# A change to a kernel

A Trainium2 kernel in raw Bass. Each change is traced through the code before it is run; then its result is given, and at the end why.

## The inputs

From the reference program:

~~~python
kernel_name = 'mk_seq_preln_d1_jaxref_r8_60f580'
_drawn_inputs = setup_inputs
def setup_inputs(seed: int=0):
    np.random.seed(seed)
    _w = jnp.asarray
    def _L0_attn_setup():
        import jax, jax.numpy as jnp
        import numpy as np
        DIM = 128
        H = 16
        HD = DIM // H
        BS = 64
        SPARSITY = 0.95
        SCALE = HD ** (-0.5)
        key = jax.random.key(seed)
        k1, k2, k3 = jax.random.split(key, 3)
        B, N = (2, 256)
        x = jax.random.normal(k1, (B, N, DIM), jnp.float32)
        qkv_w = jax.random.normal(k2, (3 * DIM, DIM), jnp.float32) * DIM ** (-0.5)
        proj_w = jax.random.normal(k3, (DIM, DIM), jnp.float32) * DIM ** (-0.5)
        proj_b = jnp.zeros((DIM,), jnp.float32)
        return {'x': x, 'qkv_w': qkv_w, 'proj_w': proj_w, 'proj_b': proj_b}
    _L0_attn_in = _L0_attn_setup()
    def _L0_ffn_setup():
        import jax, jax.numpy as jnp
        import numpy as np
        B, S, D, H, E, K = (4, 256, 128, 512, 4, 2)
        key = jax.random.key(seed)
        ks = jax.random.split(key, 7)
        s1 = 1.0 / np.sqrt(D)
        s2 = 1.0 / np.sqrt(H)
        return {'x': jax.random.normal(ks[0], (B, S, D), jnp.float32), 'w1': jax.random.uniform(ks[1], (E, D, H), jnp.float32, -s1, s1), 'b1': jax.random.uniform(ks[2], (E, H), jnp.float32, -s1, s1), 'w2': jax.random.uniform(ks[3], (E, H, D), jnp.float32, -s2, s2), 'b2': jax.random.uniform(ks[4], (E, D), jnp.float32, -s2, s2), 'wr': jax.random.uniform(ks[5], (D, E), jnp.float32, -s1, s1), 'br': jax.random.uniform(ks[6], (E,), jnp.float32, -s1, s1)}
    _L0_ffn_in = _L0_ffn_setup()
    _d = {'L0_attn_x': _L0_attn_in['x'], 'L0_attn_qkv_w': _L0_attn_in['qkv_w'], 'L0_attn_proj_w': _L0_attn_in['proj_w'], 'L0_attn_proj_b': _L0_attn_in['proj_b'], 'L0_ffn_w1': _L0_ffn_in['w1'], 'L0_ffn_b1': _L0_ffn_in['b1'], 'L0_ffn_w2': _L0_ffn_in['w2'], 'L0_ffn_b2': _L0_ffn_in['b2'], 'L0_ffn_wr': _L0_ffn_in['wr'], 'L0_ffn_br': _L0_ffn_in['br']}
    _x0 = _d['L0_attn_x']
    _d['L0_attn_x'] = jax.random.normal(jax.random.fold_in(jax.random.key(seed), 1), (16, 512, 128), dtype=_x0.dtype)
    del _x0
    return _d
def setup_inputs(seed=0):
    import zlib
    import numpy as np
    out = dict(_drawn_inputs(seed))
    spreads = {'L0_attn_proj_b': (0.0, 0.1)}
    factors = {}
    for name, (base, spread) in spreads.items():
        noise = np.random.default_rng([zlib.crc32(name.encode()), seed]).standard_normal(out[name].shape)
        drawn = base * np.exp(spread * noise) if base else spread * noise
        out[name] = jnp.asarray(drawn.astype(out[name].dtype))
    for name, factor in factors.items():
        out[name] = (out[name] * factor).astype(out[name].dtype)
    return out
~~~

## The kernel

This version passes the check below. Parts that the changes do not touch are left out, as marked.

~~~python
from contextlib import ExitStack
import numpy as np
import concourse.bass as bass
from concourse import mybir
F32 = mybir.dt.float32
F32R = mybir.dt.float32r
BF16 = mybir.dt.bfloat16
U32 = mybir.dt.uint32
U16 = mybir.dt.uint16
ALU = mybir.AluOpType
ACT = mybir.ActivationFunctionType
AXX = mybir.AxisListType.X
P = 128
B, N, D = 16, 512, 128
H = 16
HD = D // H
BS = 64
M = N // BS
T = N // P
SCALE = HD ** -0.5
EPS = 1e-5
E, HID = 4, 512
C = HID // P
QUADS = 4
HQ = H // QUADS
HH = H // 2
HALF = M // 2
KEYS = 2 * BS
# ... lines 29 to 32 left out
ROW = 3 * BS
FAR = 1e30
VW = 32
UP_SPREAD = 3 * C + 1
class Bank:
    def __init__(self, full, free):
        self.full, self.free, self.at = full, free, {}
    def next(self, *use):
        self.at[use] = len(self.at) + 1
        return self.at[use] - 1
# ... lines 43 to 48 left out
def layer(nc, x, wqkv_t, wproj_t, proj_b, w1, b1_t, w2, b2, wr, br, ident, head_sum,
          head_one, block_rank, row_mine, row_base, expert_before, expert_rows, own_block, head_mask,
          query_rows, key_rows, out):
    with ExitStack() as ctx:
        def sb(name, shape, dt=F32):
            return ctx.enter_context(nc.sbuf_tensor(name, shape, dt))
# ... lines 55 to 60 left out
        wproj = sb("wproj", [P, D])
# ... lines 62 to 67 left out
        idn = sb("idn", [P, P])
# ... lines 69 to 74 left out
        neg_half = sb("neg_half", [P, T])
# ... lines 76 to 78 left out
        mT = sb("mT", [P, E])
        NX, N2, NG = 3, 3, E
        xs = [sb(f"xs{i}", [P, T, D]) for i in range(NX)]
        x2 = [sb(f"x2{i}", [P, T, D]) for i in range(N2)]
        stats = sb("stats", [P, T, 6])
        mv = sb("mv", [P, T, 2])
        veps = sb("veps", [P, T])
        rstd = sb("rstd", [P, T])
# ... lines 87 to 93 left out
        vals = [sb(f"vals{i}", [P, M, KEYS]) for i in range(2)]
# ... lines 95 to 102 left out
        crank = sb("crank", [P, M])
# ... lines 104 to 116 stand in the diff
        mv2 = sb("mv2", [P, T, 2])
        veps2 = sb("veps2", [P, T])
        rstd2 = sb("rstd2", [P, T])
# ... lines 120 to 124 left out
        level, before = sb("level", [P, T, E, E]), sb("before", [P, T, E, E])
# ... lines 126 to 135 left out
        own = sb("own", [P, M, M])
        hmask = sb("hmask", [P, H])
        gmax, gsumr = sb("gmax", [P, 1]), sb("gsumr", [P, 1])
        hid = sb("hid", [P, E * C, N])
        w1_landing = hid[:, 0:E, :]
        b2s, cexp, mexp = (hid[0:E, 3 * E, n * D:(n + 1) * D] for n in range(3))
        gq, gk, gqh, gbh, gp, gpT, gv, gatt = (hid[:, n, :] for n in range(8))
        gv, gatt = (r.rearrange("p (t d) -> p t d", d=D) for r in (gv, gatt))
        gbh = gbh[0:M * M, :]
        qrows, krows, gbias = hid[0:M * M, 8, :], hid[0:M * M, 9, :], hid[0:M * M, 11, 0:P]
# ... lines 146 to 152 left out
        o_ps = ps("o_ps", [P, HQ, P])
        v_ps = ps("v_ps", [P, N])
        a_ps = ps("a_ps", [P, N])
        y_ps = ps("y_ps", [P, N])
# ... lines 157 to 164 left out
        bank_a, bank_v, bank_y = (Bank(sem(f"{n}_full"), sem(f"{n}_free")) for n in "avy")
        banks = {"a": (bank_a, a_ps), "v": (bank_v, v_ps), "y": (bank_y, y_ps)}
        dve_set, bias_hidden, bias_mask, experts_added, w1_copied, w1_split = (
            sem(n) for n in ("dve_set", "bias_hidden", "bias_mask", "experts_added", "w1_copied", "w1_split"))
        constant_out = sem("constant_out")
        mean_done, rstd_done, xpb_done, xn_done, xnhi_done = (
            sem(n) for n in ("mean_done", "rstd_done", "xpb_done", "xn_done", "xnhi_done"))
# ... lines 172 to 174 left out
        scored, blockmaxed, shifted, exped, weighted_done = (
            sem(n) for n in ("scored", "blockmaxed", "shifted", "exped", "weighted_done"))
        o_copied, o_turned, att_done, k_high = sem("o_copied"), sem("o_turned"), sem("att_done"), sem("k_high")
        mean2_done, rstd2_done, xn2_done, split_hi, split_lo = (
            sem(n) for n in ("mean2_done", "rstd2_done", "xn2_done", "split_hi", "split_lo"))
        logits_less, gexp_done, up_full, gelued = (
            sem(n) for n in ("logits_less", "gexp_done", "up_full", "gelued"))
# ... lines 182 to 188 stand in the diff
            return k % C if k < UP_SPREAD else 2 + k % 2
# ... lines 190 to 204 left out
        stages = (2, 3, 4, 5)
# ... lines 206 to 211 left out
        def heads_of(ap):
            return ap.rearrange("p (h o) -> p h o", o=1)
        def block_ap(ap):
# ... lines 215 to 220 stand in the diff
                pe.matmul(dst, left_hi, right_lo, start=False, stop=False)
                return pe.matmul(dst, left_lo, right_hi, start=False, stop=True)
            def columns(b, use, src):
                was = bank_a.next(use, b)
                if was:
                    pe.wait_ge(bank_a.free, was)
# ... lines 227 to 229 left out
            def a_columns(b):
                pe.wait_ge(xn_done, b + 1)
                columns(b, "xnT", xn)
# ... lines 233 to 240 left out
            def a_products(b):
                was = bank_a.next("products", b)
                pe.wait_ge(bank_a.free, was)
                pe.wait_ge(qk_done, b + 1)
                pe.matmul(a_ps[:, 0:M * M], hsum[:], qk[:].rearrange("p m n -> p (m n)"),
                          start=True, stop=True).then_inc(bank_a.full, 1)
            def scores(b, m):
# ... lines 248 to 254 left out
                if m < 2 and b >= 2:
                    pe.wait_ge(gelued, UPS * (b - 2) + (UP_SPREAD if m == 0 else UPS))
                elif u >= 2:
                    pe.wait_ge(exped, u - 1)
                for g in range(QUADS):
                    queries = qdiag[m // HALF][:, g, :, m % HALF * BS:(m % HALF + 1) * BS]
                    ins = pe.matmul(s_ps[i][:, g * HQ * BS:(g + 1) * HQ * BS].rearrange("p (h s) -> p h s", s=BS), keys[j][:, m, g, :],
                                    queries, start=g % 2 == 0, stop=False, skip_group_check=True)
# ... lines 263 to 275 stand in the diff
                pe.wait_ge(bank_v.free, was)
                for k in range(2):
                    ins = pe.transpose(v_ps[:, k * P // 2:(k + 1) * P // 2].bitcast(BF16), rmax[m % 2][:, k, :], idn16[:])
                ins.then_inc(bank_v.full, 1)
            def shift(b, m):
                i = m % 2
                pe.wait_ge(bank_v.free, bank_v.at["max", b, m])
# ... lines 283 to 287 left out
                ins.then_inc(shifted, 1)
# ... lines 289 to 315 stand in the diff
            def c_route(b, tiles):
                if tiles[0] == 0:
                    was = bank_a.next("route", b)
                    pe.wait_ge(bank_a.free, was)
# ... lines 320 to 323 left out
            def c_up(b, k):
                e, c, i = k // C, k % C, up_bank(k)
# ... lines 326 to 333 stand in the diff
                    pe.wait_ge(gelued, UPS * b)
# ... lines 335 to 338 left out
            def c_down(b, n, bank="y"):
                (of, dst), e, c = banks[bank], n // C, n % C
                if c == 0:
                    was = of.next("down", b, e)
# ... lines 343 to 348 left out
            def c_gates(b):
                was = bank_a.next("gate", b)
                pe.wait_ge(gate_done, b + 1)
                pe.wait_ge(bank_a.free, was)
                pe.transpose(a_ps[0:E * T, 0:P], gate[:].rearrange("p e t -> p (e t)"), idn[:]).then_inc(bank_a.full, 1)
# ... lines 354 to 361 left out
            def bias_out():
                was = bank_y.next("bias_out", 0)
# ... lines 364 to 368 left out
                ins.then_inc(bank_y.full, 1)
            def bias_sum():
                was = bank_y.next("bias_sum", 0)
                pe.wait_ge(bank_y.free, was)
# ... lines 373 to 379 stand in the diff
                pe.wait_ge(sel_out[0], 16)
                pe.wait_ge(bank_y.free, len(bank_y.at))
                for _ in range(times):
                    pe.matmul(y_ps[:, 0:3 * D], wqkvhi[:, 0:D], wqkvhi[:], start=True, stop=True)
            def begin(b):
# ... lines 385 to 390 stand in the diff
            project(0, "k", "y")
            project(0, "v", "v")
# ... lines 393 to 398 left out
            project(1, "q")
            a_products(1)
# ... lines 401 to 423 stand in the diff
                    if m in (3, 5, 7):
                        o_columns(b, (m - 3) // 2)
                    if m in (4, 6):
                        o_project(b, (m - 4) // 2)
                    if ahead and m in stages[:3]:
# ... lines 429 to 464 stand in the diff
                for n in range(C * e, C * (e + 1)):
                    c_down(b, n, bank)
# ... lines 467 to 490 left out
        def vector(v):
# ... lines 492 to 504 left out
            def rows(src, m_v, rs, dst, done):
# ... lines 506 to 508 left out
            def a_stats(b):
                v.wait_ge(x_in[b % NX], 16 * times(b, NX))
# ... lines 511 to 517 stand in the diff
                v.wait_ge(xnhi_done, b + 1)
                v.tensor_tensor(xnlo[:], a_ps[:], xnhi[:].bitcast(F32), ALU.subtract).then_inc(bank_a.free, 1)
            def a_q_sum(b):
                v.wait_ge(bank_a.full, bank_a.at["q", b])
                return step(v.tensor_reduce(qsum[:], block_ap(a_ps[:]), AXX, ALU.add))
            def a_q_parts(b):
                if b >= 1:
                    v.wait_ge(q_out, 2 * 16 * b)
                v.wait_ge(dve_step, step(v.tensor_copy(qhi, a_ps[:])))
                v.tensor_tensor(qlo, a_ps[:], qhi.bitcast(F32), ALU.subtract).then_inc(bank_a.free, 1)
            def a_k_low(b):
                kview = block_ap(a_ps[:])
                v.wait_ge(k_high, b + 1)
                total = step(v.tensor_reduce(ksum[:], kview, AXX, ALU.add))
                v.tensor_tensor(stage[:, :, 0, :], kview, stage[:, :, 1, :].bitcast(F32), ALU.subtract).then_inc(bank_a.free, 1)
                return total
# ... lines 534 to 544 left out
            def a_qk(total):
                v.wait_ge(dve_step, total)
                v.tensor_tensor(qk[:], heads_of(qsum[:]).broadcast_to([P, M, M]),
                                ksum[:].rearrange("p (o n) -> p o n", o=1).broadcast_to([P, M, M]),
                                ALU.mult).then_inc(qk_done, 1)
# ... lines 550 to 574 left out
            def row_max(b, m):
                u = b * M + m
                v.wait_ge(bank_v.full, bank_v.at["max", b, m])
                if u >= 2:
                    v.wait_ge(shifted, u - 1)
                v.tensor_reduce(nmax[m % 2][:].rearrange("h (b c) -> h b c", b=2),
# ... lines 581 to 607 stand in the diff
                v.wait_ge(bank_a.full, bank_a.at["v", min(b + 2, B - 1)])
                if b == B - 1:
                    v.wait_ge(up_full, UPS * b)
                v.tensor_copy(xn2hi[:], xn2T[:]).then_inc(split_hi, 1)
            def c_route(b):
                v.wait_ge(bank_a.full, bank_a.at["route", b])
                v.tensor_tensor(logit[:], a_ps[:, 0:T * E].rearrange("p (t e) -> p t e", e=E),
                                brs[:].rearrange("p (o e) -> p o e", o=1).broadcast_to([P, T, E]), ALU.add).then_inc(bank_a.free, 1)
            def c_logits(b):
# ... lines 617 to 640 left out
            def c_gates_turned(b):
                v.wait_ge(bank_a.full, bank_a.at["gate", b])
                if b >= 1:
                    v.wait_ge(gates_out, 16 * b)
                v.tensor_copy(gateT[:], a_ps[0:E * T, 0:P]).then_inc(bank_a.free, 1)
# ... lines 646 to 668 left out
            def bias_out():
                v.wait_ge(bank_y.full, bank_y.at["bias_out", 0])
                v.tensor_tensor(cexp, y_ps[0:E, 0:D], b2s, ALU.add).then_inc(bank_y.free, 1)
            def bias_sum():
                v.wait_ge(bank_y.full, bank_y.at["bias_sum", 0])
                v.tensor_tensor(mexp, y_ps[0:E, 0:D], cexp, ALU.subtract).then_inc(bank_y.free, 1)
                v.wait_ge(bank_y.free, bank_y.at["bias_sum", 0])
                v.tensor_tensor(mexp, mexp, b2s, ALU.add).then_inc(experts_added, 1)
            v.memset(hone[:], 0.0).then_inc(dve_set, 1)
# ... lines 678 to 687 stand in the diff
            v.tensor_copy(wqkvhi[:], wqkv[:]).then_inc(dve_set, 1)
            v.wait_ge(dve_set, WQKV_HI)
            v.tensor_tensor(wqkvlo[:], wqkv[:], wqkvhi[:].bitcast(F32), ALU.subtract).then_inc(dve_set, 1)
# ... lines 691 to 698 left out
            tied = a_select(0)
            v.tensor_copy(idn16[:], idn[:]).then_inc(dve_set, 1)
# ... lines 701 to 704 left out
            a_qk(total)
            a_q_parts(1)
# ... lines 707 to 721 stand in the diff
                    if m in (4, 6):
                        o_project(b, (m - 4) // 2)
# ... lines 724 to 729 left out
                    if ahead and m == 2:
                        q_total = a_q_sum(b + 1)
                        a_q_parts(b + 1)
                    if ahead and m == 3:
                        k_total = a_k_low(b + 1)
# ... lines 735 to 763 stand in the diff
            c_gated(b - 1, 0)
            c_route(b)
            ranked = c_logits(b)
# ... lines 767 to 781 left out
        def scalar(act):
            def a_columns(b):
                act.wait_ge(bank_a.full, bank_a.at["xnT", b])
                if b >= 3:
                    act.wait_ge(up_full, UPS * (b - 2))
                act.copy(xnhi[:], a_ps[:]).then_inc(xnhi_done, 1)
            def a_v(b, bank="a"):
                of, src = banks[bank]
# ... lines 790 to 793 left out
                act.copy(stage[:, :, 2, :].bitcast(F32), block_ap(src[:])).then_inc(of.free, 1)
            def a_k_high(b):
                act.wait_ge(bank_a.full, bank_a.at["k", b])
                act.wait_ge(table_out, 16 * b)
# ... lines 798 to 807 stand in the diff
                if u >= 2:
                    act.wait_ge(weighted_done, u - 1)
                act.activation(prob[m % 2][:].rearrange("p h s -> p (h s)"), s_ps[m % 2][:], ACT.Exp,
                               scale=SCALE).then_inc(exped, 1)
# ... lines 812 to 826 stand in the diff
                    act.wait_ge(split_hi, b)
                    act.wait_ge(split_lo, b)
                    act.wait_ge(bank_a.full, bank_a.at["route", b - 1])
                act.copy(xn2T[:], a_ps[:]).then_inc(bank_a.free, 1)
            def c_logits(b):
                act.wait_ge(logits_less, b + 1)
                act.activation(gexp[:], gexp[:], ACT.Exp).then_inc(gexp_done, 1)
            def c_up(b, k):
                act.wait_ge(up_full, UPS * b + k + 1)
                if k == 3 * E and b == 0:
                    act.wait_ge(constant_out, 16)
                if k % C == 0 and b >= 1:
                    of = bank_of("down", b - 1, k // C)
                    act.wait_ge(of.full, of.at["down", b - 1, k // C])
                act.activation(hid[:, k, :], up_ps[up_bank(k)], ACT.Gelu, bias=b1s[:, k:k + 1]).then_inc(gelued, 1)
            a_columns(0)
            a_v(0, "v")
            a_columns(1)
            a_v(1, "v")
# ... lines 846 to 882 stand in the diff
            for k in range(UPS):
                c_up(B - 1, k)
        def pool(g):
            inverses = 0
            def inverse(b, m_v, ve, rs, mean_of, done):
# ... lines 888 to 893 left out
            def a_rows(b):
                i = b % NX
                g.wait_ge(xn_done, b + 1)
                g.tensor_tensor(xs[i][:], xs[i][:], projb[:].rearrange("p (o d) -> p o d", o=1).broadcast_to([P, T, D]),
                                ALU.add).then_inc(xpb_done, 1)
# ... lines 899 to 908 left out
            def c_split(b):
                g.wait_ge(split_hi, b + 1)
                g.tensor_tensor(xn2lo[:], xn2T[:], xn2hi[:].bitcast(F32), ALU.subtract).then_inc(split_lo, 1)
# ... lines 912 to 927 left out
            g.wait_ge(dve_set, NEG_HALF)
# ... lines 929 to 932 left out
            a_rows(0)
# ... lines 934 to 959 stand in the diff
                c_sum(b - 1, e)
            for e in range(1, E):
                c_sum(b, e)
        def sync(s):
# ... lines 964 to 970 stand in the diff
                    s.dma_start(dst if isinstance(dst, bass.AP) else dst[:], src).then_inc(arrived, 16)
            def put_table(b, of_k, of_v):
                s.wait_ge(of_k.free, of_k.at["k", b])
# ... lines 974 to 980 stand in the diff
                if b >= 2:
# ... lines 982 to 1016 left out
            def take_values(b):
# ... lines 1018 to 1024 stand in the diff
                take_values(b)
                take_keys(b, 1)
            def store(b):
                of = bank_of("turned", b)
                s.wait_ge(of.free, of.at["turned", b])
                s.dma_start(out[b].rearrange("(t p) d -> p t d", p=P), x2[b % N2][:]).then_inc(out_done[b % N2], 16)
# ... lines 1031 to 1066 left out
            place_q(1, 0)
# ... lines 1068 to 1074 stand in the diff
                if b >= 1 and b + 1 < B:
                    put_q(b + 1)
# ... lines 1077 to 1088 stand in the diff
                        take_gate(b - 1, e)
# ... lines 1090 to 1322 left out
            def inverse(names, m_v, ve, rs):
                g.wait_ge(turn, begins[names[0],])
                g.tensor_scalar(ve[:], m_v[:, :, 1], EPS, None, ALU.add).then_inc(turn, 1)
                g.wait_ge(turn, begins[names[1],])
                g.tensor_tensor(rs[:], ve[:], neg_half[:], ALU.pow).then_inc(turn, 1)
# ... lines 1328 to 1334 left out
        tied = nc.values_load(tieflag[0:1, 0:1], min_val=0, max_val=1)
# ... lines 1336 to 1397 left out
~~~

## The check

Each version is built for the chip and then run in the instruction-level simulator with its race detector on. The run must end, and the outputs must be finite and agree with the reference within bounds. A version can fail by a data race, a semaphore race, a deadlock, NaN or inf, wrong values, a read of memory that it has not written, or a refusal by the build. The simulator fills memory that was never written with NaN and refuses most reads of bytes that still belong to an earlier tile.

## Change 1, to the kernel above

~~~diff
--- before.py
+++ after.py
@@ -104,13 +104,14 @@
         selected = sb("selected", [P, HD * ROW])
         index = [sb(f"index{i}", [P, 1], U32) for i in range(2)]
         ties = sb("ties", [P, B])
-        vaug = [sb(f"vaug{i}", [P, H, VW]) for i in range(2)]
+        vaug = [sb(f"vaug{i}", [P, H, VW]) for i in range(3)]
         rmax = [sb(f"rmax{i}", [P, 2, P], BF16) for i in range(2)]
         idn16 = sb("idn16", [P, P], BF16)
         nmax = [sb(f"nmax{i}", [P, BS], BF16) for i in range(2)]
         prob = [sb(f"prob{i}", [P, H, BS]) for i in range(2)]
         oT = sb("oT", [P, HQ, P])
         rden = sb("rden", [P, H])
+        exp_loaded = sb("exp_loaded", [P, T])
         att = sb("att", [P, H, HD])
         attT = sb("attT", [P, P])
         stats2 = sb("stats2", [P, T, 6])
@@ -182,7 +183,7 @@
         gate_done, gates_out, summed = sem("gate_done"), sem("gates_out"), sem("summed")
         gate_in = [sem(f"gate_in{i}") for i in range(NG)]
         dve_step, tie_most, tie_turned = sem("dve_step"), sem("tie_most"), sem("tie_turned")
-        HONE_ZERO, NEG_HALF, ONES4, VAUG_ZERO, VAUG_ONE, WQKV_HI, WQKV_LO, IDN16 = 1, 2, 3, 7, 9, 10, 11, 12
+        HONE_ZERO, NEG_HALF, ONES4, VAUG_ZERO, VAUG_ONE, WQKV_HI, WQKV_LO, IDN16 = 1, 2, 3, 8, 11, 12, 13, 14
         up_ps = [s_ps[0][:, 0:N], s_ps[0][:, N:], s_ps[1][:, 0:N], s_ps[1][:, N:]]
         UPS = E * C
         def up_bank(k):
@@ -215,6 +216,10 @@
             return ap.rearrange("p (m s) -> p m s", s=BS)
         def bank_of(*use):
             return next(of for of, _ in banks.values() if use in of.at)
+        def home_of(*use):
+            return next(place for place in banks.values() if use in place[0].at)
+        def pair_at(u):
+            return divmod(u // 2, T)
         def tensor(pe):
             def exact(dst, left_hi, left_lo, right_hi, right_lo):
                 pe.matmul(dst, left_hi, right_hi, start=True, stop=False)
@@ -263,13 +268,14 @@
                     if g % 2:
                         ins.then_inc(scored, 1)
             def values(b, m):
-                was = bank_v.next("values", b, m)
+                of, dst = banks["y" if b < 2 else "v"]
+                was = of.next("values", b, m)
                 if was:
-                    pe.wait_ge(bank_v.free, was)
+                    pe.wait_ge(of.free, was)
                 if m == 0:
                     pe.wait_ge(own_v_in[b % 2], 16 * times(b, 2))
                     pe.wait_ge(sel_v_in[b % 2], 16 * times(b, 2))
-                pe.transpose(v_ps[:, 0:P], vals[b % 2][:, m, :], idn[:]).then_inc(bank_v.full, 1)
+                pe.transpose(dst[:, 0:P], vals[b % 2][:, m, :], idn[:]).then_inc(of.full, 1)
             def row_max(b, m):
                 was = bank_v.next("max", b, m)
                 pe.wait_ge(blockmaxed, 2 * (b * M + m) + 2)
@@ -289,27 +295,37 @@
             def weighted(b, m):
                 i, u = m % 2, b * M + m
                 pe.wait_ge(exped, u + 1)
-                pe.wait_ge(bank_v.free, bank_v.at["values", b, m])
+                of = bank_of("values", b, m)
+                pe.wait_ge(of.free, of.at["values", b, m])
                 if i == 0 and u >= 2:
-                    pe.wait_ge(att_done, u // 2)
+                    pe.wait_ge(o_copied if b < 2 else att_done, u // 2)
                 for h in range(H):
                     ins = pe.matmul(o_ps[32 * (h % HQ):32 * (h % HQ) + VW, h // HQ, i * BS:(i + 1) * BS],
-                                    vaug[i][:, h, :], prob[i][:, h, :], start=True, stop=True)
+                                    vaug[u % 3][:, h, :], prob[i][:, h, :], start=True, stop=True)
                 ins.then_inc(weighted_done, 1)
-            def o_rows(b, pair):
+            def o_rows(b, pair, bank=None):
+                dst = o_ps
+                if bank:
+                    of, dst = banks[bank]
+                    dst = dst[:].rearrange("p (a c) -> p a c", c=P)
+                    pe.wait_ge(of.free, of.next("rows", b, pair))
                 pe.wait_ge(o_copied, b * T + pair + 1)
                 for a in range(HQ):
-                    ins = pe.transpose(o_ps[:, a, :], oT[:, a, :], idn[:])
-                ins.then_inc(o_turned, 1)
-            def o_columns(b, pair):
-                was = bank_v.next("att", b, pair)
+                    ins = pe.transpose(dst[:, a, :], oT[:, a, :], idn[:])
+                ins.then_inc(of.full if bank else o_turned, 1)
+            def o_columns(b, pair, bank="v"):
+                of, dst = banks[bank]
+                was = of.next("att", b, pair)
                 pe.wait_ge(att_done, b * T + pair + 1)
-                pe.wait_ge(bank_v.free, was)
-                pe.transpose(v_ps[:, 0:P], att[:].rearrange("p h d -> p (h d)"), idn[:]).then_inc(bank_v.full, 1)
-            def o_project(b, pair):
-                was = bank_v.next("proj", b, pair)
-                pe.wait_ge(bank_v.free, was)
-                pe.matmul(v_ps[:, 0:P], attT[:], wproj[:], start=True, stop=True).then_inc(bank_v.full, 1)
+                pe.wait_ge(of.free, was)
+                pe.transpose(dst[:, 0:P], att[:].rearrange("p h d -> p (h d)"), idn[:]).then_inc(of.full, 1)
+            def o_project(b, pair, bank="v"):
+                of, dst = banks[bank]
+                was = of.next("proj", b, pair)
+                att_of = bank_of("att", b, pair)
+                pe.wait_ge(att_of.free, att_of.at["att", b, pair])
+                pe.wait_ge(of.free, was)
+                pe.matmul(dst[:, 0:P], attT[:], wproj[:], start=True, stop=True).then_inc(of.full, 1)
             def c_columns(b):
                 pe.wait_ge(xn2_done, b + 1)
                 columns(b, "xn2T", xn2)
@@ -326,8 +342,8 @@
                 if k == 0:
                     pe.wait_ge(split_hi, b + 1)
                     pe.wait_ge(split_lo, b + 1)
-                    if b == 0:
-                        pe.wait_ge(w1_split, E)
+                if b == 0 and c == 0:
+                    pe.wait_ge(w1_split, e + 1)
                 if up_before(k) is not None:
                     pe.wait_ge(gelued, UPS * b + up_before(k) + 1)
                 elif b == B - 1:
@@ -373,7 +389,7 @@
                 pe.wait_ge(dve_set, ONES4)
                 pe.matmul(y_ps[0:E, 0:D], ones4[:], cexp, start=True, stop=True).then_inc(bank_y.full, 1)
             def bias_columns():
-                bank_y.next("bias_columns", 0)
+                pe.wait_ge(bank_y.free, bank_y.next("bias_columns", 0))
                 pe.wait_ge(experts_added, 1)
                 pe.transpose(y_ps[:, 0:E], mexp, idn[0:E, 0:E]).then_inc(bank_y.full, 1)
             def keep_busy(times):
@@ -385,6 +401,37 @@
                 scores(b, 0)
                 if b >= 1:
                     values(b, 0)
+            def early(b):
+                for m in range(M):
+                    u, (att_to, rows_to) = b * M + m, (("a", "y"), ("y", "v"))[b]
+                    row_max(b, m)
+                    if m + 1 < M:
+                        scores(b, m + 1)
+                    if m + 1 < M and u >= 1:
+                        values(b, m + 1)
+                    shift(b, m)
+                    if u == 0:
+                        values(b, m)
+                        values(b, m + 1)
+                    if u >= 4 and u % 2 == 0:
+                        o_columns(*pair_at(u - 4), att_to)
+                    if u >= 5 and u % 2:
+                        o_project(*pair_at(u - 5), att_to)
+                    if u >= 3 and u % 2:
+                        o_rows(*pair_at(u - 3), rows_to)
+                    if m >= 1:
+                        weighted(b, m - 1)
+                    if b == 1 and m == 1:
+                        a_columns(b + 1)
+                    if b == 1 and m in stages[:3]:
+                        project(b + 1, "qkv"[stages.index(m)])
+                    if b == 1 and m == stages[3]:
+                        a_products(b + 1)
+                    if b == 1 and m == 6:
+                        c_columns(b - 1)
+                    if b == 1 and m == 7:
+                        c_route(b - 1, range(T))
+                weighted(b, M - 1)
             pe.wait_ge(weights_in, FIRST)
             a_columns(0)
             pe.wait_ge(dve_set, WQKV_LO)
@@ -401,23 +448,45 @@
             keep_busy(10)
             begin(0)
             pe.wait_ge(dve_set, IDN16)
-            for b in range(B):
-                ahead = b >= 1 and b + 1 < B
+            early(0)
+            begin(1)
+            early(1)
+            for k in range(UPS):
+                c_up(0, k)
+                if k == 0:
+                    o_columns(1, T - 2)
+                if k == 1:
+                    o_rows(1, T - 1)
+                    bias_out()
+                if k == 2:
+                    o_project(1, T - 2)
+                if k == 3:
+                    o_columns(1, T - 1)
+                if k == 4:
+                    bias_sum()
+                if k == 5:
+                    o_project(1, T - 1)
+                if k == 6:
+                    c_gates(0)
+                if k == 8:
+                    bias_columns()
+                if k == UP_SPREAD:
+                    begin(2)
+            for b in range(2, B):
+                ahead = b + 1 < B
                 for m in range(M):
-                    if m >= 1 and b >= 2:
+                    if m >= 1:
                         weighted(b, m - 1)
                     row_max(b, m)
-                    if m >= 1 and b < 2:
-                        weighted(b, m - 1)
                     edge = m in (0, M - 1)
-                    if b >= 2 and edge:
+                    if edge:
                         c_down(b - 2, 2 * m)
                     if m + 1 < M:
                         scores(b, m + 1)
                     shift(b, m)
-                    if b >= 1 and m == 0:
+                    if m == 0:
                         c_columns(b - 1)
-                    if b >= 1 and m == 1:
+                    if m == 1:
                         c_route(b - 1, (2, 3))
                     if m in (2, 4, 6):
                         o_rows(b, (m - 2) // 2)
@@ -429,36 +498,30 @@
                         project(b + 1, "qkv"[stages.index(m)])
                     if ahead and m == stages[3]:
                         a_products(b + 1)
-                    if b >= 2 and not edge:
+                    if not edge:
                         c_down(b - 2, 2 * m)
                     if ahead and m == 1:
                         a_columns(b + 1)
-                    if b >= 2:
-                        c_down(b - 2, 2 * m + 1)
-                    if b == 0 and m == 0:
-                        values(b, m)
+                    c_down(b - 2, 2 * m + 1)
                     if m + 1 < M:
                         values(b, m + 1)
-                    if b >= 1 and m == 0:
+                    if m == 0:
                         c_route(b - 1, (0, 1))
-                    if b == 1 and m >= 3 and m < 6:
-                        (bias_out, bias_sum, bias_columns)[m - 3]()
                 weighted(b, M - 1)
                 o_project(b, T - 2)
                 for k in range(UPS):
-                    if b >= 1:
-                        c_up(b - 1, k)
+                    c_up(b - 1, k)
                     if k == 1:
                         o_rows(b, T - 1)
                     if k == 3:
                         o_columns(b, T - 1)
                     if k == 5:
                         o_project(b, T - 1)
-                    if k == 6 and b >= 1:
+                    if k == 6:
                         c_gates(b - 1)
-                    if k == 8 and b >= 2:
+                    if k == 8:
                         c_turn(b - 2)
-                    if k == (UP_SPREAD if b >= 1 else 0) and b + 1 < B:
+                    if k == UP_SPREAD and b + 1 < B:
                         begin(b + 1)
             b = B - 1
             def c_downs(b, e, bank):
@@ -511,7 +574,7 @@
                 mean(xs[b % NX], stats, mv, mean_done)
             def a_rows(b):
                 v.wait_ge(rstd_done, b + 1)
-                if b >= 2:
+                if b >= 3:
                     v.wait_ge(bank_a.full, bank_a.at["xn2T", b - 2])
                 rows(xs[b % NX], mv, rstd, xn, xn_done)
             def a_columns(b):
@@ -581,27 +644,38 @@
                                 v_ps[:, 0:P].bitcast(BF16).rearrange("h (b g c) -> h b c g", b=2, g=4), AXX, ALU.max,
                                 negate=True).then_inc(bank_v.free, 1)
             def o_rows(b, pair):
-                n, heads = b * T + pair, o_ps[:].rearrange("p a (h r) -> p (a h) r", r=VW)
-                v.wait_ge(o_turned, n + 1)
+                n, src = b * T + pair, o_ps[:].rearrange("p a c -> p (a c)")
+                if n < 2 * T - 1:
+                    of, src = home_of("rows", b, pair)
+                    v.wait_ge(of.full, of.at["rows", b, pair])
+                else:
+                    v.wait_ge(o_turned, n - (2 * T - 2))
+                heads = src[:, :].rearrange("p (a r) -> p a r", r=VW)
                 v.wait_ge(dve_step, step(v.reciprocal(heads_of(rden[:]), heads[:, :, HD:HD + 1])))
                 if n >= 1:
-                    v.wait_ge(bank_v.full, bank_v.at["att", (n - 1) // T, (n - 1) % T])
-                v.tensor_tensor(att[:], heads[:, :, 0:HD], heads_of(rden[:]).broadcast_to([P, H, HD]),
-                                ALU.mult).then_inc(att_done, 1)
+                    was = ("att", (n - 1) // T, (n - 1) % T)
+                    v.wait_ge(bank_of(*was).full, bank_of(*was).at[was])
+                ins = v.tensor_tensor(att[:], heads[:, :, 0:HD], heads_of(rden[:]).broadcast_to([P, H, HD]), ALU.mult)
+                ins.then_inc(att_done, 1)
+                if n < 2 * T - 1:
+                    v.wait_ge(att_done, n + 1)
+                    v.sem_inc(of.free, 1)
             def o_project(b, pair):
-                v.wait_ge(bank_v.full, bank_v.at["proj", b, pair])
+                of, src = home_of("proj", b, pair)
+                v.wait_ge(of.full, of.at["proj", b, pair])
                 if pair == 0:
                     v.wait_ge(xpb_done, b + 1)
                     if b >= N2:
                         v.wait_ge(out_done[b % N2], 16 * times(b - N2, N2))
-                v.tensor_tensor(x2[b % N2][:, pair, :], v_ps[:, 0:P], xs[b % NX][:, pair, :],
-                                ALU.add).then_inc(bank_v.free, 1)
+                v.tensor_tensor(x2[b % N2][:, pair, :], src[:, 0:P], xs[b % NX][:, pair, :],
+                                ALU.add).then_inc(of.free, 1)
             def c_stats(b):
-                v.wait_ge(bank_v.free, bank_v.at["proj", b, T - 1])
+                of = bank_of("proj", b, T - 1)
+                v.wait_ge(of.free, of.at["proj", b, T - 1])
                 mean(x2[b % N2], stats2, mv2, mean2_done)
             def c_rows(b):
                 v.wait_ge(rstd2_done, b + 1)
-                v.wait_ge(bank_a.full, bank_a.at["xnT", min(b + 1, B - 1)])
+                v.wait_ge(bank_a.full, bank_a.at["xnT", 2 if b == 0 else min(b + 1, B - 1)])
                 rows(x2[b % N2], mv2, rstd2, xn2, xn2_done)
             def c_split(b):
                 v.wait_ge(bank_a.free, bank_a.at["xn2T", b])
@@ -678,10 +752,11 @@
             v.memset(neg_half[:], -0.5).then_inc(dve_set, 1)
             v.memset(ones4[:], 1.0).then_inc(dve_set, 1)
             for i in range(2):
+                v.memset(rmax[i][:], 0.0).then_inc(dve_set, 1)
+            for i in range(3):
                 v.memset(vaug[i][:], 0.0).then_inc(dve_set, 1)
-                v.memset(rmax[i][:], 0.0).then_inc(dve_set, 1)
             v.wait_ge(dve_set, VAUG_ZERO)
-            for i in range(2):
+            for i in range(3):
                 v.memset(vaug[i][:, :, HD:HD + 1], 1.0).then_inc(dve_set, 1)
             a_stats(0)
             v.wait_ge(weights_in, FIRST)
@@ -707,15 +782,55 @@
             tied = a_select(1)
             bias_masked()
             block_max(0, 0)
-            for b in range(B):
-                ahead = b >= 1 and b + 1 < B
+            for b in range(2):
+                for m in range(M):
+                    u = b * M + m
+                    row_max(b, m)
+                    if b == 1 and m == 7:
+                        c_split(0)
+                    if m + 1 < M:
+                        block_max(b, m + 1)
+                    if u >= 5 and u % 2:
+                        o_project(*pair_at(u - 5))
+                    if u >= 3 and u % 2:
+                        o_rows(*pair_at(u - 3))
+                    if b == 0 and m == 4:
+                        a_stats(2)
+                    if b == 1 and m == 0:
+                        a_rows(2)
+                    if b == 1 and m == 1:
+                        a_columns(2)
+                    if b == 1 and m == 2:
+                        q_total = a_q_sum(2)
+                        a_q_parts(2)
+                    if b == 1 and m == 3:
+                        k_total = a_k_low(2)
+                        a_qk(max(q_total, k_total))
+                        c_stats(0)
+                    if b == 1 and m == 4:
+                        c_rows(0)
+                    if b == 1 and m == 5:
+                        tied = a_select(2)
+                if b == 0:
+                    block_max(1, 0)
+            c_route(0)
+            ranked = c_logits(0)
+            o_rows(1, T - 1)
+            bias_out()
+            o_project(1, T - 2)
+            c_gates(0, ranked)
+            bias_sum()
+            a_stats(3)
+            o_project(1, T - 1)
+            c_stats(1)
+            c_rows(1)
+            c_gates_turned(0)
+            block_max(2, 0)
+            for b in range(2, B):
+                ahead = b + 1 < B
                 for m in range(M):
                     row_max(b, m)
-                    if b == 1 and m == 4:
-                        bias_out()
-                    if b == 1 and m == 5:
-                        bias_sum()
-                    if b >= 1 and m == 1:
+                    if m == 1:
                         c_route(b - 1)
                     if m + 1 < M:
                         block_max(b, m + 1)
@@ -735,29 +850,23 @@
                         a_qk(max(q_total, k_total))
                     if ahead and m == 5:
                         tied = a_select(b + 1)
-                    if b >= 1 and m == 6:
+                    if m == 6:
                         ranked = c_logits(b - 1)
                         c_split(b - 1)
-                    if b >= 1 and m == 7:
+                    if m == 7:
                         c_gates(b - 1, ranked)
-                    if b >= 2 and m % 2:
+                    if m % 2:
                         c_gated(b - 2, m // 2)
                 o_project(b, T - 2)
-                if b == 0:
-                    block_max(b + 1, 0)
-                if b >= 1 and b + 2 < B:
+                if b + 2 < B:
                     a_stats(b + 2)
                 o_rows(b, T - 1)
                 o_project(b, T - 1)
                 c_stats(b)
-                if b == 0:
-                    a_stats(b + 2)
                 c_rows(b)
-                if b >= 1:
-                    c_gates_turned(b - 1)
-                if b >= 2:
-                    c_add(b - 2)
-                if b >= 1 and b + 1 < B:
+                c_gates_turned(b - 1)
+                c_add(b - 2)
+                if b + 1 < B:
                     block_max(b + 1, 0)
             b = B - 1
             c_split(b)
@@ -798,10 +907,11 @@
                 act.copy(stage[:, :, 1, :], block_ap(a_ps[:])).then_inc(k_high, 1)
             def values(b, m):
                 u = b * M + m
-                act.wait_ge(bank_v.full, bank_v.at["values", b, m])
-                if u >= 2:
-                    act.wait_ge(weighted_done, u - 1)
-                act.copy(vaug[m % 2][:, :, 0:HD], v_ps[:, 0:P].rearrange("p (h d) -> p h d", d=HD)).then_inc(bank_v.free, 1)
+                of, src = home_of("values", b, m)
+                act.wait_ge(of.full, of.at["values", b, m])
+                if u >= 3:
+                    act.wait_ge(weighted_done, u - 2)
+                act.copy(vaug[u % 3][:, :, 0:HD], src[:, 0:P].rearrange("p (h d) -> p h d", d=HD)).then_inc(of.free, 1)
             def shift_exp(b, m):
                 u = b * M + m
                 act.wait_ge(shifted, u + 1)
@@ -812,15 +922,20 @@
             def o_copy(b, pair):
                 n = b * T + pair
                 act.wait_ge(weighted_done, 2 * n + 2)
-                if n >= 1:
-                    act.wait_ge(o_turned, n)
+                if 1 <= n < 2 * T:
+                    was = ("rows", (n - 1) // T, (n - 1) % T)
+                    act.wait_ge(bank_of(*was).full, bank_of(*was).at[was])
+                elif n >= 1:
+                    act.wait_ge(o_turned, n - (2 * T - 1))
                 act.copy(oT[:].rearrange("p a c -> p (a c)"), o_ps[:].rearrange("p a c -> p (a c)")).then_inc(o_copied, 1)
             def o_columns(b, pair):
                 n = b * T + pair
-                act.wait_ge(bank_v.full, bank_v.at["att", b, pair])
+                of, src = home_of("att", b, pair)
+                act.wait_ge(of.full, of.at["att", b, pair])
                 if n >= 1:
-                    act.wait_ge(bank_v.full, bank_v.at["proj", (n - 1) // T, (n - 1) % T])
-                act.copy(attT[:], v_ps[:, 0:P]).then_inc(bank_v.free, 1)
+                    was = ("proj", (n - 1) // T, (n - 1) % T)
+                    act.wait_ge(bank_of(*was).full, bank_of(*was).at[was])
+                act.copy(attT[:], src[:, 0:P]).then_inc(of.free, 1)
             def c_columns(b):
                 act.wait_ge(bank_a.full, bank_a.at["xn2T", b])
                 if b >= 1:
@@ -846,37 +961,67 @@
             act.wait_ge(experts_in, THIRD)
             act.activation(g1[:], b1s[:].rearrange("p (e c) -> p e c", e=E), ACT.Gelu).then_inc(bias_hidden, 1)
             act.wait_ge(dve_set, VAUG_ONE)
-            for b in range(B):
+            act.activation(exp_loaded[:], neg_half[:], ACT.Exp)
+            for b in range(2):
+                for m in range(M):
+                    u = b * M + m
+                    if m + 1 < M and u >= 1:
+                        values(b, m + 1)
+                    shift_exp(b, m)
+                    if u == 0:
+                        values(b, m)
+                        values(b, m + 1)
+                    if m in (2, 4, 6):
+                        o_copy(b, (m - 2) // 2)
+                    if u >= 4 and u % 2 == 0:
+                        o_columns(*pair_at(u - 4))
+                    if b == 1 and m == 1:
+                        a_columns(2)
+                    if b == 1 and m == stages[1]:
+                        a_k_high(2)
+                    if b == 1 and m == stages[2]:
+                        a_v(2)
+                    if b == 1 and m == 6:
+                        c_columns(0)
+                o_copy(b, T - 1)
+                if b == 0:
+                    values(1, 0)
+            o_columns(1, T - 2)
+            c_logits(0)
+            for k in range(UPS):
+                c_up(0, k)
+                if k == 3:
+                    o_columns(1, T - 1)
+                if k == 8:
+                    act.wait_ge(bank_y.full, bank_y.at["bias_columns", 0])
+                    act.copy(mT[:], y_ps[:, 0:E]).then_inc(bank_y.free, 1)
+                if k == UP_SPREAD:
+                    values(2, 0)
+            for b in range(2, B):
                 for m in range(M):
                     if m in (2, 4, 6):
                         o_copy(b, (m - 2) // 2)
                     shift_exp(b, m)
-                    if b >= 1 and m == 0:
+                    if m == 0:
                         c_columns(b - 1)
-                    if b >= 1 and b + 1 < B and m == 1:
+                    if b + 1 < B and m == 1:
                         a_columns(b + 1)
-                    if b >= 1 and b + 1 < B and m == stages[1]:
+                    if b + 1 < B and m == stages[1]:
                         a_k_high(b + 1)
-                    if b >= 1 and b + 1 < B and m == stages[2]:
+                    if b + 1 < B and m == stages[2]:
                         a_v(b + 1)
                     if m in (3, 5, 7):
                         o_columns(b, (m - 3) // 2)
-                    if b == 0 and m == 0:
-                        values(b, m)
                     if m + 1 < M:
                         values(b, m + 1)
-                    if b >= 1 and m == 7:
+                    if m == 7:
                         c_logits(b - 1)
-                if b == 1:
-                    act.wait_ge(bank_y.full, bank_y.at["bias_columns", 0])
-                    act.copy(mT[:], y_ps[:, 0:E]).then_inc(bank_y.free, 1)
                 o_copy(b, T - 1)
                 for k in range(UPS):
-                    if b >= 1:
-                        c_up(b - 1, k)
+                    c_up(b - 1, k)
                     if k == 3:
                         o_columns(b, T - 1)
-                    if k == (UP_SPREAD if b >= 1 else 0) and b + 1 < B:
+                    if k == UP_SPREAD and b + 1 < B:
                         values(b + 1, 0)
             c_columns(B - 1)
             c_logits(B - 1)
@@ -934,26 +1079,32 @@
             a_select(0)
             a_rows(1)
             a_select(1)
-            for b in range(B):
+            inverse(2, mv, veps, rstd, mean_done, rstd_done)
+            a_rows(2)
+            inverse(0, mv2, veps2, rstd2, mean2_done, rstd2_done)
+            split_w1(0)
+            a_select(2)
+            split_w1(1)
+            split_w1(2)
+            c_split(0)
+            split_w1(3)
+            inverse(3, mv, veps, rstd, mean_done, rstd_done)
+            inverse(1, mv2, veps2, rstd2, mean2_done, rstd2_done)
+            for b in range(2, B):
                 for m in range(M):
-                    if b >= 1 and b + 1 < B:
+                    if b + 1 < B:
                         if m == 1:
                             a_rows(b + 1)
                         if m == stages[3] + 1:
                             a_select(b + 1)
-                    if b == 1 and m >= 2 and m < 2 + E:
-                        split_w1(m - 2)
-                    if b >= 2 and m in (4, 6):
+                    if m in (4, 6):
                         c_sum(b - 2, m // 2 - 1)
-                    if b >= 1 and m == 6:
+                    if m == 6:
                         c_split(b - 1)
-                if b >= 2:
-                    c_sum(b - 2, E - 1)
-                if b >= 1 and b + 2 < B:
+                c_sum(b - 2, E - 1)
+                if b + 2 < B:
                     inverse(b + 2, mv, veps, rstd, mean_done, rstd_done)
                 inverse(b, mv2, veps2, rstd2, mean2_done, rstd2_done)
-                if b == 0:
-                    inverse(b + 2, mv, veps, rstd, mean_done, rstd_done)
             b = B - 1
             c_split(b)
             for e in range(1, E):
@@ -964,7 +1115,8 @@
             def load_x(b):
                 i = b % NX
                 if b >= NX:
-                    s.wait_ge(bank_v.free, bank_v.at["proj", b - NX, T - 1])
+                    of = bank_of("proj", b - NX, T - 1)
+                    s.wait_ge(of.free, of.at["proj", b - NX, T - 1])
                 s.dma_start(xs[i][:], x[b].rearrange("(t p) d -> p t d", p=P)).then_inc(x_in[i], 16)
             def load(arrays, arrived):
                 for dst, src in arrays:
@@ -974,7 +1126,8 @@
                 s.wait_ge(of_v.free, of_v.at["v", b])
                 s.dma_start(channels_of(table[b]), stage[:].bitcast(F32).rearrange("p n t s -> p n (t s)")).then_inc(table_out, 16)
                 if b >= 2:
-                    s.wait_ge(bank_v.full, bank_v.at["values", b - 2, M - 1])
+                    of = bank_of("values", b - 2, M - 1)
+                    s.wait_ge(of.full, of.at["values", b - 2, M - 1])
                 s.dma_start(vals[b % 2][:, :, 0:BS], stage[:, :, VALUE, :].bitcast(F32)).then_inc(own_v_in[b % 2], 16)
             def take_own(b):
                 s.wait_ge(table_out, 16 * (b + 1))
@@ -1018,7 +1171,8 @@
                 for half in range(2):
                     s.wait_ge(sel_out[half], 16 * (b + 1))
                 if b >= 2:
-                    s.wait_ge(bank_v.full, bank_v.at["values", b - 2, M - 1])
+                    of = bank_of("values", b - 2, M - 1)
+                    s.wait_ge(of.full, of.at["values", b - 2, M - 1])
                 s.dma_start(vals[b % 2][:, :, BS:], values_of(chosen[b])).then_inc(sel_v_in[b % 2], 16)
             def take_selected(b):
                 take_keys(b, 0)
@@ -1068,7 +1222,7 @@
             load(heavy, heavy_in)
             place_q(1, 1)
             for b in range(B):
-                if b >= 1 and b + 2 < B:
+                if b >= 2 and b + 2 < B:
                     load_x(b + 2)
                 if b >= 3:
                     store(b - 3)
@@ -1077,12 +1231,14 @@
                     place_q(b + 1, 0)
                     put_table(b + 1, bank_a, bank_a)
                     take_own(b + 1)
+                    if b == 1:
+                        load_x(b + 2)
                     put_selected(b + 1)
                     take_selected(b + 1)
+                    place_q(b + 1, 1)
                     if b == 1:
                         s.wait_ge(experts_added, 1)
                         s.dma_start(constant, mexp).then_inc(constant_out, 16)
-                    place_q(b + 1, 1)
                 if b >= 1:
                     put_gates(b - 1)
                     for e in range(E):
~~~

### Trace

1. Hunks in order.
   - `vaug` grows from two to three buffers; `exp_loaded` is added; the `dve_set` constants are renumbered.
   - `home_of` and `pair_at` are added.
   - `values` uses bank y for b < 2, and `weighted` reads `vaug[u % 3]`. `o_rows`, `o_columns` and `o_project` take a bank.
   - `c_up` waits `w1_split` per expert; `bias_columns` gains a wait.
   - `early` and a separate `c_up(0, k)` loop replace the first two trips on PE. Vector, scalar and pool get matching prologues.
   - `a_rows` waits from b >= 3, and `c_rows(0)` waits for `xnT` of 2.
   - Sync moves `load_x(3)`, `place_q` and the constant store.

2. Constants. Memsets give 3, then two `rmax` (5), then three `vaug` (8 = VAUG_ZERO), then three ones (11 = VAUG_ONE). WQKV_HI 12, WQKV_LO 13 and IDN16 14 follow. Scalar's Exp into `exp_loaded` reads `neg_half` after waiting for 11, which covers 2. The counts agree.

3. `vaug[u % 3]`: does the copy of u wait for its last reader, u-3? `weighted_done >= u - 2` means weighted(0..u-3) have finished. At u = 3 it needs 1, and `weighted(0, 0)` is issued in PE's m = 1, before it is needed. At u = 16 it needs 14, which has been issued. Closed.

4. Bank y in `early(0)`. At m = 0, values 0 and 1; each later m takes values m+1. At m = 3, `o_rows(0,0)` goes to y after values(0,4) is freed by scalar. At m = 4, values(0,5) waits for vector's `v.sem_inc(of.free, 1)`, which stands behind `v.wait_ge(att_done, n + 1)`. The reciprocal has already been waited for through `dve_step`, so the increment comes after both PSUM reads. Vector runs `block_max(b, m + 1)` ahead of `o_rows`, so PE's next `row_max` is fed. No cycle here.

5. `o_ps` reuse. `weighted` at u = 4 waits `o_copied >= 2`, the copy of pair 1. With transposes going elsewhere, that copy is the only reader. Pair n = 7 transposes in place: `o_turned` becomes 1, vector waits 7 - 6 = 1, scalar at n = 8 waits 8 - 7 = 1, and `weighted` at u = 16 waits `att_done >= 8`. The switch agrees.

6. `att` and `attT`. u = 4 and 6 put pairs 0 and 1 in a; u = 8 and 10 put pairs 2 and 3 in y; u = 12 and 14 put (1,0) and (1,1) in y; the rest use v. Vector waits the previous `att` full and scalar the previous `proj` full, both looked up in the actual bank. PE's program is traced first, so the keys exist.

7. `early(1)`. At m = 1, y takes values(1,2), then proj(0,2); v takes rows(0,3); a takes `xnT` of 2. At m = 2 scalar's `o_copy(1, 0)` needs weighted(9), which PE issues after `o_columns(0,3)`; that transpose needs only values(1,3) freed, earlier in scalar's same trip. At m = 3 vector does `o_project(0,3)`, `o_rows(1,0)`, then `a_k_low(2)`, the order in which PE feeds them. At m = 7 `c_split(0)` waits for scalar's m = 6 `c_columns(0)`, whose transpose PE issues at m = 6. No cycle.

8. `a_rows(2)` loses its wait on `xn2T`. Nothing writes `xn2` before it; `xnT` of 1 was read before vector's own `a_columns(1)` passed `xnhi_done >= 2`. `c_rows(0)` then waits for `xnT` of 2, and `c_rows(1)` follows `c_split(0)`, which waited for the free of `xn2T` 0. The xn buffers stay ordered.

9. The `c_up(0)` loop. Vector's `o_rows(1,3)`, `bias_out`, `o_project(1,2)`, `c_gates`, `bias_sum`, `o_project(1,3)` match PE's k = 1, 1, 2, 4 and 5. `up_ps` aliases `s_ps`; weighted(1,7) waited `exped >= 16`, so the scores have been read. `mexp` in `hid[0:E, 12]` is protected by `constant_out` at k = 12, and PE's `bias_columns` at k = 8 precedes `up_full` 13. That slice is safe.

10. Sync. `load_x(3)` waits for proj(0,3) free on y, at m = 3 of `early(1)`. The constant store now follows `place_q(2,1)`, so waiting for `experts_added` does not hold back the second half of the queries of batch 2. Closed.

11. The per-expert wait. Before, `pe.wait_ge(w1_split, E)` at k = 0 held every up product of batch 0. Now e = 0 waits only for 1. Is `w1_split` needed for more than the weights PE reads? The declaration says `w1_landing = hid[:, 0:E, :]`: w1 lands in `hid[:, 0..3, :]`. Scalar writes that memory: `act.activation(hid[:, k, :], up_ps[up_bank(k)], ACT.Gelu, ...)`. So k = 3 overwrites the landing of expert 3, while PE for k = 0..3 has waited only `w1_split >= 1`.

12. Pool's order is `split_w1(0)`, `a_select(2)`, `split_w1(1)`, `split_w1(2)`, `c_split(0)`, `split_w1(3)`. PE's k = 0 waits `split_lo >= 1`, raised by `c_split(0)`. The first three splits stand before that on Pool. For elementwise work, each Q7 core keeps to its own 16 partitions and takes its share of instructions in turn, as the Trainium skill's GPSIMD page states, so slots 0 to 2 have a barrier of sorts. `split_w1(3)` stands behind `c_split(0)`, and nothing in that wait covers it.

13. Does another edge cover slot 3 before gelu k = 3? Scalar waits `up_full >= 4`. PE up to k = 3 waits for bank v and y frees and `att_done`, from vector and scalar. Pool's signals after the last split are `rstd_done` for 3 and `rstd2_done` for 1. The latter is consumed by vector's `c_rows(1)`, after `o_project(1, T - 1)`, which PE feeds at k = 5. The other printed wait in Scalar's `c_up` for batch 0 is `constant_out` at k = 12. No printed edge exists; the removed wait was the edge.

14. The body of `split_w1` is left out, so its source operand is unseen. The printed names (`w1_landing`, `w1_copied`, `w1_split`) and the former wait for all E fit a read of the landing slice. With such a read, slot 3 is read by Pool and written by scalar unordered.

15. Weighing. Bank rotation, buffer counts and the separate prologues close, with no deadlock found. What remains is `hid[:, 3, :]`: Pool's last split against the gelu of k = 3, ordered formerly by `w1_split >= E` and now by nothing printed. The forecast is a data race there; the remaining doubt is the unseen operand of `split_w1`.

Verdict before the run: it fails with a data race (chance of passing: 32 in 100).

### Result

The version failed with a data race.

~~~text
RaceCondition: Single-core race (core 0)
WRITE(hid) without proper synchronization with prior op READ(hid) which is Pool instruction #32, but this WRITE is only synchronized with Pool instructions through #30.
Prior Instruction I-14447 :  PL TensorTensor wait:S[w1_copied]>=4 out=[dt.float32r@w1lo_set+1536:[[2048, 128], [1, 512]]] in=[dt.float32@hid_set+1536:[[8192, 128], [1, 512]], dt.float32@w1hi_set+1536:[[2048, 128], [1, 512]]] op=AluOpType.subtract  update:S[w1_split]++1
Current Instruction I-12570 : ACT Activation wait:S[up_full]>=4 out=[dt.float32@hid_set+1536:[[8192, 128], [1, 512]]] in=[dt.float32@s_ps1_set+512:[[1024, 128], [1, 512]], dt.float32@b1s_set+3:[[16, 128], [1, 1]], 1, 0] func=ActivationFunctionType.Gelu  update:S[gelued]++1
~~~

## Trying a fix

Step 11 found the missing edge and step 13 found no substitute. The message confirms it: Pool #32 reads `hid+1536`, slot 3, and raises `w1_split`, while scalar's gelu behind `up_full>=4` is ordered only through #30. Each landing-slot overwrite needs its expert's split, so the wait belongs at that write.

~~~diff
--- before.py
+++ after.py
@@ -954,4 +954,6 @@
                     of = bank_of("down", b - 1, k // C)
                     act.wait_ge(of.full, of.at["down", b - 1, k // C])
+                if b == 0 and k < E:
+                    act.wait_ge(w1_split, k + 1)
                 act.activation(hid[:, k, :], up_ps[up_bank(k)], ACT.Gelu, bias=b1s[:, k:k + 1]).then_inc(gelued, 1)
             a_columns(0)
~~~

Gelu k = 3 now waits for the fourth split, and slots 0 to 2 wait for theirs; PE keeps its per-expert wait. Pool reaches `split_w1(3)` behind `c_split(0)`, which needs vector and no gelu, so no cycle appears. Later increments come from Pool after the counted ones. The remaining risk is a second fault after k = 3, in the new hand-over to batch 2, which the stopped run never reached. Chance of passing: 83 in 100.

The patched version passed the check.

The run confirms that the added order removes the race and that no second fault shows; it was not run on a chip. The patch cures the fault. Its waits at k = 0 to 2 add nothing, since PE's `w1_split` and `split_lo` waits already cover those slots. It gives up overlap: every Gelu from k = 3 on follows all four splits. "No cycle appears" rested partly on the left-out body of `split_w1`; the run bears it out.

## Why change 1 failed

The deciding rule is that an overwrite needs an edge from the last reader. PE's full wait at k = 0 supplied it: every `up_full` implied that all four splits had read the landing. The Trainium skill's architecture page says engines run in parallel and order only by semaphores, so on a chip the subtract could read Gelu values in place of w1 and leave a wrong `w1lo` for expert 3 (not run).

The trace in hindsight. Steps 11 to 13 decided it. Step 14 rested on the left-out body of `split_w1`; the message settles that doubt, since its subtract reads `hid`.

Step 7 says the transpose of `o_columns(0,3)` "needs only values(1,3) freed". That is false: it also waits `pe.wait_ge(att_done, b * T + pair + 1)`, that is 4, raised by Vector's `o_rows(0,3)` at m = 1. PE issues its part of that at m = 1 as well, so the conclusion of no cycle there stands, and the patched version ran to its end.

To carry over. When a wait is narrowed from all pieces to one piece at a time, list every engine that relied on the full wait, including one that overwrites the pieces' landing memory and was ordered only through the narrowed wait.
